# A change to a kernel

A Trainium2 kernel in raw Bass. Each change is traced through the code before it is run; then its result is given, and at the end why.

## The inputs

From the reference program:

~~~python
kernel_name = 'mk_prb_d1_jaxref_r8_1775c2'
~~~

The reference program's inputs, by name, type and shape:

~~~text
L0_attn_hidden_states: float32 [8, 256, 128]
L0_attn_Wq: float32 [128, 128]
L0_attn_Wf: float32 [128, 128]
L0_attn_Wi: float32 [128, 128]
L0_attn_g_weight: float32 [128]
L0_attn_Wo: float32 [128, 128]
L0_ffn_centroids: float32 [8, 128]
L0_ffn_Wp: float32 [128, 128]
L0_ffn_bp: float32 [128]
L0_ffn_W1: float32 [8, 128, 512]
L0_ffn_b1: float32 [8, 512]
L0_ffn_W2: float32 [8, 512, 128]
L0_ffn_b2: float32 [8, 128]
~~~

## The kernel

This version passes the check below. Parts that the changes do not touch are left out, as marked.

~~~python
from contextlib import ExitStack
import numpy as np
import concourse.bass as bass
from concourse import mybir
F32 = mybir.dt.float32
F32R = mybir.dt.float32r
I32 = mybir.dt.int32
U32 = mybir.dt.uint32
ALU = mybir.AluOpType
ACT = mybir.ActivationFunctionType
AX = mybir.AxisListType
P = 128
def gla_and_routed_experts(
    nc: bass.Bass,
    x_in: bass.AP,
    wq_in: bass.AP,
    wf_in: bass.AP,
    wi_in: bass.AP,
    gw_in: bass.AP,
    wo_in: bass.AP,
    cent_in: bass.AP,
    wp_in: bass.AP,
# ... lines 23 to 28 left out
):
    BATCH, T, D = x_in.shape
    H = 8
    DK = D // H
    E, _, F = w1_in.shape
    N = BATCH * T
    NB = N // P
    GB = 2
    G = BATCH // GB
    GT = GB * T
    BPG = GT // P
    TOPK = 2
    TILES = (N * TOPK + E * (P - 1)) // P
    FC = F // P
    RING = 4
    BANK = 512
    TP = T + 2
    LN_EPS = RMS_EPS = 1e-5
    MAX_NORM, BALL_EPS, NORM_CAP = 0.95, 1e-7, 0.99
    ARG_MIN = float(np.float32(1.0) + np.float32(BALL_EPS))
    FAR = 1e30
    RSQRT_GUESS = float(0x5F3759DF)
    NEWTON = 3
    RMS_STEPS = 3 + 3 * NEWTON
    QUERIES_AT = 3
    DIFFERENCES_AT = (1, 4, 7)
    ROUTING_EACH = 2
    RANK_AT = 9
    ON_POOL = (9, 11, 13)
    WARM = 20
    QSCALE = float(DK) ** -0.5
    assert D == P and GB == 2 and GT == BANK and F == BANK and TILES == 39 and DK * H == D
    ROWS_OUT = TOPK * N
    xs_dram = nc.dram_tensor("rows_by_expert", (TILES * P, D + 1), F32).ap()
    ys_dram = nc.dram_tensor("expert_rows_out", (ROWS_OUT, D), F32).ap()
    with ExitStack() as ctx:
        def sb(name, shape, dt=F32):
            return ctx.enter_context(nc.sbuf_tensor(name, shape, dt))
        def sem(name):
            return ctx.enter_context(nc.semaphore(name))
        pair = [ctx.enter_context(nc.psum_tensor(f"pair{i}", [P, GB, BANK], F32)) for i in range(2)]
        bank = [pair[i // 2][:, i % 2, :] for i in range(4)]
        bank += [ctx.enter_context(nc.psum_tensor(f"bank{i}", [P, BANK], F32)) for i in range(4, 8)]
        x_sb = sb("x_sb", [P, NB, D])
        xn = sb("xn", [P, NB, D + 1])
        xn_t = sb("xn_t", [P, G, GT])
        acc = x_sb
        stats = sb("stats", [P, NB, 6])
# ... lines 77 to 79 left out
        halves = sb("halves", [P, NB])
        wq = sb("wq", [P, D])
        wf = sb("wf", [P, D])
        wi = sb("wi", [P, D])
        wp = sb("wp", [P, D])
        wo = sb("wo", [P, D])
        gwo = sb("gwo", [P, D])
        gw = sb("gw", [P, 1])
        bp = sb("bp", [P, 1])
        w1 = sb("w1", [P, E, F])
        w2 = sb("w2", [P, E, FC * D])
        b1_rows = sb("b1_rows", [E * FC, P])
        b1 = sb("b1", [P, E, FC])
        b2 = sb("b2", [P, E, D])
        ident = sb("ident", [P, P])
        ones = sb("ones", [P, P])
        before = sb("before", [P, P])
        head_ones = sb("head_ones", [P, D])
        spread = sb("spread", [P, DK, D], F32R)
        gather = sb("gather", [P, DK, D])
        no_rows = sb("no_rows", [P, D + 1])
        iota_e = sb("iota_e", [P, E])
        iota_e8 = sb("iota_e8", [P, E])
        tile_row = sb("tile_row", [1, TILES])
        not_first = sb("not_first", [P, E, NB])
        q_t = sb("q_t", [P, G, GT])
        gate = sb("gate", [P, BATCH, TP])
        v_t = sb("v_t", [P, BATCH, TP + 1])
        dv_f = sb("dv_f", [P, 2, GB, TP])
        dv_hi = sb("dv_hi", [P, BATCH, TP], F32R)
        dv_lo = sb("dv_lo", [P, BATCH, TP], F32R)
        sig_q = sb("sig_q", [P, 2, GT])
        state = sb("state", [P, 4, GB, TP])
        qstate = sb("qstate", [P, 2, GT])
        q_v = sb("q_v", [P, GT])
        o_t = sb("o_t", [P, GT])
        o_sq = sb("o_sq", [P, GT])
        norm2 = sb("norm2", [P, BPG])
        rms = sb("rms", [P, 3, BPG])
        xp_t = sb("xp_t", [P, 2, GT])
        xp_sq = sb("xp_sq", [P, NB, D])
        xnorm = sb("xnorm", [P, NB])
        cent = sb("cent", [E, D])
        cent_sq = sb("cent_sq", [E, D])
        cent_p = sb("cent_p", [E, D])
        cent_s = sb("cent_s", [E, 4])
        cp_t = sb("cp_t", [P, E])
# ... lines 127 to 151 left out
        xs_t = [sb(f"xs_t{i}", [P, P]) for i in range(2)]
        hg = [xn_t[:, i, :] for i in range(RING)]
        hb = [sb(f"hb{i}", [P, F]) for i in range(2)]
        yb = [sb(f"yb{i}", [P, D]) for i in range(RING)]
        y_rows = sb("y_rows", [P, TOPK, NB, D])
        spread_f = y_rows[:, 0, :, :]
        s_x = [sem(f"s_x{g}") for g in range(G)]
        s_wproj = sem("s_wproj")
        s_wexp = sem("s_wexp")
        s_wo = sem("s_wo")
        s_cent = sem("s_cent")
        s_const = sem("s_const")
        s_zero = sem("s_zero")
        s_zfill = sem("s_zfill")
# ... lines 166 to 170 left out
        s_fp = sem("s_fp")
        s_ip = sem("s_ip")
        s_qp = sem("s_qp")
# ... lines 174 to 176 left out
        s_rp = sem("s_rp")
        s_gate = sem("s_gate")
        s_v = sem("s_v")
        s_sigq = sem("s_sigq")
        s_q = sem("s_q")
        s_dvf = sem("s_dvf")
        s_dvh = sem("s_dvh")
        s_dvl = sem("s_dvl")
        s_gwo = sem("s_gwo")
        s_cp = sem("s_cp")
        s_cpt = sem("s_cpt")
        s_cpe = sem("s_cpe")
        s_route = sem("s_route")
        s_rank = sem("s_rank")
        s_pos = sem("s_pos")
        s_ended = sem("s_ended")
# ... lines 193 to 199 left out
        s_red = sem("s_red")
        s_qsum = sem("s_qsum")
        s_qv = sem("s_qv")
        s_ot = sem("s_ot")
# ... lines 204 to 231 left out
        LAG = 3
        ROUNDS = (TILES - LAG) // RING
        assert ROUNDS * RING + LAG == TILES
        def multiplied(n):
            if isinstance(n, int) and n < DK:
                if n in ON_POOL:
                    return s_qs_pool, ON_POOL.index(n) + 1
                return s_qs, n + 1 - len([m for m in ON_POOL if m < n])
            return s_qs, n + 1 - len(ON_POOL)
# ... lines 241 to 243 left out
        def _(sp):
            for g in range(G):
                sp.dma_start(x_sb[:, g * BPG:(g + 1) * BPG, :], x_rows[:, g * BPG:(g + 1) * BPG, :]).then_inc(s_x[g], 16)
                if g == 0:
                    sp.dma_start(cent[:], cent_in).then_inc(s_cent, 16)
            sp.dma_start(b1_rows[:], b1_in.rearrange("e (c p) -> (e c) p", p=P)).then_inc(s_b1in, 16)
            sp.wait_ge(s_zero, 1)
            sp.dma_start(xs_dram.rearrange("(n p) d -> p n d", p=P),
                         no_rows[:].unsqueeze(1).to_broadcast([P, TILES, D + 1])).then_inc(s_zfill, 16)
            sp.dma_start(wo[:], wo_in).then_inc(s_wo, 16)
            sp.dma_start(gw[:], gw_in.rearrange("(p o) -> p o", o=1)).then_inc(s_wo, 16)
            sp.dma_start(w1[:], w1_in.rearrange("e d f -> d e f")).then_inc(s_wexp, 16)
# ... lines 256 to 259 left out
            def load_rows(t, u):
                sp.dma_start(xs[u][:], xs_dram[bass.ds(t * P, P), :]).then_inc(s_xs[u], 16)
# ... lines 262 to 277 left out
            for g in range(G):
                for k in range(TOPK):
                    sp.dma_start(y_rows[:, k, g * BPG:(g + 1) * BPG, :], ys_rows[:, k, g * BPG:(g + 1) * BPG, :]).then_inc(s_yg[g], 16)
            def store(first, last):
                sp.dma_start(out_rows[:, first:last, :], acc[:, first:last, :]).then_inc(s_out, 16)
            for g in range(G - 1):
                sp.wait_ge(s_fin, g + 1)
# ... lines 285 to 291 left out
        def _(pool):
            step = [0]
            def link(ins):
                step[0] += 1
                ins.then_inc(s_const, 1)
                pool.wait_ge(s_const, step[0])
            nc.gpsimd.memset(ones[:], 1.0).then_inc(s_const, 1)
            step[0] += 1
            link(nc.gpsimd.memset(ident[:], 0.0))
            link(nc.gpsimd.affine_select(out=ident[:], in_=ident[:], compare_op=ALU.not_equal, fill=1.0,
                                         base=0, pattern=[[-1, P]], channel_multiplier=1))
            link(nc.gpsimd.memset(v_t[:, :, 0:1], 0.0))
            link(nc.gpsimd.memset(v_t[:, :, T + 1:TP + 1], 0.0))
            link(nc.gpsimd.memset(gate[:, :, 0:1], 0.0))
            link(nc.gpsimd.memset(gate[:, :, T + 1:TP], 0.0))
            link(nc.gpsimd.memset(no_rows[:, 0:D], 0.0))
            nc.gpsimd.memset(no_rows[:, D:D + 1].bitcast(I32), ROWS_OUT).then_inc(s_zero, 1)
            link(nc.gpsimd.affine_select(out=before[:], in_=ones[:], compare_op=ALU.is_gt, fill=0.0,
                                         base=0, pattern=[[1, P]], channel_multiplier=-1))
            link(nc.gpsimd.iota(iota_e[:], [[1, E]], base=0, channel_multiplier=0, allow_small_or_imprecise_dtypes=True))
            link(nc.gpsimd.iota(iota_e8[:], [[1, E]], base=E, channel_multiplier=0, allow_small_or_imprecise_dtypes=True))
            link(nc.gpsimd.iota(tile_row[:], [[P, TILES]], base=0, channel_multiplier=0, allow_small_or_imprecise_dtypes=True))
            link(nc.gpsimd.memset(not_first[:], 1.0))
            link(nc.gpsimd.memset(not_first[:, :, 0], 0.0))
            ho = head_ones[:].rearrange("p (h d) -> p h d", h=H)
            link(nc.gpsimd.affine_select(out=ho, in_=ones[:].rearrange("p (h d) -> p h d", h=H), compare_op=ALU.is_ge,
                                         fill=0.0, base=0, pattern=[[-DK, H], [0, DK]], channel_multiplier=1))
            link(nc.gpsimd.affine_select(out=ho, in_=ho, compare_op=ALU.is_ge,
                                         fill=0.0, base=DK - 1, pattern=[[DK, H], [0, DK]], channel_multiplier=-1))
            link(nc.gpsimd.affine_select(out=gather[:].rearrange("p j (h d) -> p j h d", h=H),
                                         in_=ho.unsqueeze(1).to_broadcast([P, DK, H, DK]),
                                         compare_op=ALU.is_equal, fill=0.0, base=0,
                                         pattern=[[1, DK], [0, H], [-1, DK]], channel_multiplier=0))
            link(nc.gpsimd.memset(spread_f, 0.0))
            link(nc.gpsimd.affine_select(out=spread[:].rearrange("p j (h d) -> p j h d", h=H),
                                         in_=spread_f.rearrange("p j (h d) -> p j h d", h=H),
                                         compare_op=ALU.not_equal, fill=1.0, base=0,
                                         pattern=[[-1, DK], [-DK, H], [0, DK]], channel_multiplier=1))
            def differences(g):
                bs = slice(g * GB, (g + 1) * GB)
                pool.wait_ge(s_v, g + 1)
                nc.gpsimd.tensor_tensor(dv_f[:, g % 2], v_t[:, bs, 0:TP], v_t[:, bs, 1:TP + 1], ALU.subtract).then_inc(s_dvf, 1)
                pool.wait_ge(s_dvf, g + 1)
                pool.wait_ge(s_dvh, g + 1)
                nc.gpsimd.tensor_tensor(dv_lo[:, bs, :], dv_f[:, g % 2], dv_hi[:, bs, :].bitcast(F32), ALU.subtract).then_inc(s_dvl, 1)
            differences(0)
            for j in range(DK):
                if j in ON_POOL:
                    pool.wait_ge(s_q, 1)
                    pool.wait_ge(s_scan, j + 1)
                    pool.wait_ge(s_red, j - 1)
                    nc.gpsimd.tensor_tensor(qstate[:, j % 2].rearrange("p (b t) -> p b t", b=GB), state[:, j % 4, :, 1:T + 1],
                                            q_t[:, 0, :].rearrange("p (b t) -> p b t", b=GB), ALU.mult).then_inc(s_qs_pool, 1)
                if j in DIFFERENCES_AT:
                    differences(DIFFERENCES_AT.index(j) + 1)
            pool.wait_ge(s_xn, G)
            for k in range(TOPK):
                if k > 0:
                    pool.wait_ge(s_sent, 16 * k * NB)
                nc.gpsimd.iota(xn[:, :, D].bitcast(I32), [[P, NB]], base=k * N, channel_multiplier=1).then_inc(s_ids, 1)
                pool.wait_ge(s_ids, k + 1)
                if k == 0:
                    pool.wait_ge(s_pos, 1)
                    pool.wait_ge(s_zfill, 16)
                for n in range(NB):
                    nc.gpsimd.indirect_dma_start(
                        out=xs_dram, out_offset=bass.IndirectOffsetOnAxis(ap=pos[:, k, n:n + 1], axis=0),
                        in_=xn[:, n, :], in_offset=None).then_inc(s_sent, 16)
            pool.wait_ge(s_ended, 1)
            half = E // 2
            while half:
# ... lines 363 to 369 left out
            def return_rows(t, u):
                pool.wait_ge(s_yb, t + 1)
                pool.reg_add(limit, last_row, 0)
                nc.gpsimd.indirect_dma_start(
                    out=ys_dram, out_offset=bass.IndirectOffsetOnAxis(ap=place_y[u][:, 0:1], axis=0),
                    in_=yb[u][:], in_offset=None, bounds_check=pool.snap(limit, min_val=0, max_val=ROWS_OUT - 1), oob_is_err=False).then_inc(s_ys[u], 16)
            with pool.Fori(0, ROUNDS) as i:
                for u in range(RING):
                    return_rows(RING * i + u, u)
            for t in range(RING * ROUNDS, TILES):
                return_rows(t, t % RING)
            pool.wait_ge(s_acc, G - 1)
            for g in range(G):
                ns = slice(g * BPG, (g + 1) * BPG)
                pool.wait_ge(s_ysc, g + 1)
                nc.gpsimd.tensor_tensor(y_rows[:, 0, ns, :], y_rows[:, 0, ns, :], y_rows[:, 1, ns, :], ALU.add).then_inc(s_ysum, 1)
                pool.wait_ge(s_ysum, g + 1)
                nc.gpsimd.tensor_tensor(acc[:, ns, :], acc[:, ns, :], y_rows[:, 0, ns, :], ALU.add).then_inc(s_fin, 1)
        IDENT, EDGES, CONSTS = 3, 7, 19
        TURN_BANK = (0, 1, 2, 3)
        PP_BANK = (6, 4, 6, 4)
        I_F_Q_BANKS = ((3, 4, 5),) + ((6, 6, 6),) * (G - 1)
        @block.scalar
        def _(act):
            act.dma_start(wi[:], wi_in).then_inc(s_wproj, 16)
            act.dma_start(wf[:], wf_in).then_inc(s_wproj, 16)
            act.dma_start(wq[:], wq_in).then_inc(s_wproj, 16)
            act.dma_start(wp[:], wp_in).then_inc(s_wproj, 16)
            act.dma_start(bp[:], bp_in.rearrange("(p o) -> p o", o=1)).then_inc(s_wproj, 16)
            def channel_major(g):
                act.wait_ge(s_xtp, g + 1)
                nc.scalar.copy(xn_t[:, g, :], bank[TURN_BANK[g]][:]).then_inc(s_xnt, 1)
            def routing_projection(g):
                act.wait_ge(s_wproj, 16 * 5)
                act.wait_ge(s_pp, g + 1)
                if g >= 2:
                    act.wait_ge(s_rp, g - 1)
                nc.scalar.activation(xp_t[:, g % 2], bank[PP_BANK[g]][:], ACT.Identity, bias=bp[:, 0:1]).then_inc(s_xp, 1)
            def token_norms(g):
                act.wait_ge(s_xpt, g + 1)
                for j in range(BPG):
                    n = g * BPG + j
                    last = nc.scalar.activation(xp_sq[:, n, :], bank[5][:, j * D:(j + 1) * D], ACT.Square, accum_out=xnorm[:, n:n + 1])
                last.then_inc(s_xnorm, 1)
            def attention_projections(g):
                bs = slice(g * GB, (g + 1) * GB)
                b_i, b_f, b_q = I_F_Q_BANKS[g]
                act.wait_ge(s_ip, g + 1)
                if g == 0:
                    act.wait_ge(s_const, EDGES)
                nc.scalar.copy(v_t[:, bs, 1:T + 1], bank[b_i][:].rearrange("p (b t) -> p b t", b=GB)).then_inc(s_v, 1)
                act.wait_ge(s_fp, g + 1)
                nc.scalar.activation(gate[:, bs, 1:T + 1], bank[b_f][:].rearrange("p (b t) -> p b t", b=GB),
                                     ACT.Sigmoid).then_inc(s_gate, 1)
                act.wait_ge(s_dvf, g + 1)
                nc.scalar.copy(dv_hi[:, bs, :], dv_f[:, g % 2]).then_inc(s_dvh, 1)
                act.wait_ge(s_qp, g + 1)
                if g >= 2:
                    act.wait_ge(s_q, g - 1)
                nc.scalar.activation(sig_q[:, g % 2], bank[b_q][:], ACT.Sigmoid).then_inc(s_sigq, 1)
            channel_major(0)
            attention_projections(0)
            routing_projection(0)
            channel_major(1)
            channel_major(2)
            routing_projection(1)
            token_norms(0)
            channel_major(3)
            routing_projection(2)
            token_norms(1)
            routing_projection(3)
            token_norms(2)
            token_norms(3)
            act.wait_ge(s_wo, 32)
            nc.scalar.activation(gwo[:], wo[:], ACT.Copy, scale=gw[:, 0:1]).then_inc(s_gwo, 1)
            def attention(g):
                act.wait_ge(s_turned, g + 1)
                for j in range(BPG):
                    last = nc.scalar.activation(o_sq[:, j * D:(j + 1) * D], bank[6][:, j * D:(j + 1) * D], ACT.Square,
                                                accum_out=norm2[:, j:j + 1])
                last.then_inc(s_ms, 1)
            def turn(s, u):
                act.wait_ge(s_tr, s + 1)
                nc.scalar.copy(xs_t[u % 2][:], bank[5 - u % 2][:, 0:P]).then_inc(s_xst, 1)
            def gelu(t, u):
                act.wait_ge(s_hb, t + 1)
                nc.scalar.activation(hg[u], hb[u % 2][:], ACT.Gelu).then_inc(s_hg, 1)
            for g in range(1, G):
                attention_projections(g)
            with act.Fori(1, G - 1) as g:
                attention(g - 1)
            turn(0, 0)
            turn(1, 1)
            gelu(0, 0)
            act.wait_ge(s_l1, 1)
            turn(2, 2)
            attention(G - 2)
            gelu(1, 1)
            def steps(i):
                for u in range(RING):
                    s = RING * i + LAG + u
                    act.wait_ge(s_l1, s - 1)
                    turn(s, (LAG + u) % RING)
                    if not isinstance(s, int) or s > 4:
                        act.wait_ge(s_l2, s - 4)
                    gelu(s - 1, (LAG + u - 1) % RING)
            steps(0)
            with act.Fori(1, ROUNDS) as i:
                steps(i)
            act.wait_ge(s_l2, TILES - 4)
            gelu(TILES - 1, (TILES - 1) % RING)
            for g in range(G):
                act.wait_ge(s_yg[g], 16 * TOPK)
                for k in range(TOPK):
                    for n in range(g * BPG, (g + 1) * BPG):
# ... lines 485 to 488 left out
        def _(pe):
            pe.wait_ge(s_const, 1)
            for _ in range(WARM):
                nc.tensor.matmul(bank[5][:, 0:P], ones[:], ones[:], start=True, stop=True)
            pe.wait_ge(s_const, IDENT)
            def turn_group(g):
                pe.wait_ge(s_xn, g + 1)
                for j in range(BPG):
                    last = nc.tensor.transpose(bank[TURN_BANK[g]][:, j * P:(j + 1) * P], xn[:, g * BPG + j, 0:D], ident[:])
                last.then_inc(s_xtp, 1)
            def distances(g):
                pe.wait_ge(s_xp, g + 1)
                if g == 0:
                    pe.wait_ge(s_q, 1)
                else:
                    pe.wait_ge(s_xnorm, g)
# ... lines 505 to 507 left out
                for j in range(BPG):
                    c = (g * BPG + j) * E
                    last = nc.tensor.matmul(bank[7][:, c:c + E], xp_t[:, g % 2, j * P:(j + 1) * P], cp_t[:], start=True, stop=True)
                last.then_inc(s_rp, 1)
            turn_group(0)
            pe.wait_ge(s_cp, 1)
            nc.tensor.transpose(bank[7][:, 0:E], cent_p[:], ident[0:E, 0:E]).then_inc(s_cpe, 1)
            pe.wait_ge(s_cpt, 1)
            nc.tensor.matmul(bank[7][:, E:2 * E], ones[:], cp_sq[:], start=True, stop=True).then_inc(s_cpe, 1)
            pe.wait_ge(s_b1in, 16)
            nc.tensor.transpose(bank[7][:, 2 * E:2 * E + E * FC], b1_rows[:], ident[0:E * FC, 0:E * FC]).then_inc(s_b1t, 1)
            pe.wait_ge(s_wproj, 16 * 5)
            pe.wait_ge(s_xnt, 1)
            for w, b, done in zip((wi, wf, wq), I_F_Q_BANKS[0], (s_ip, s_fp, s_qp)):
                nc.tensor.matmul(bank[b][:], w[:], xn_t[:, 0, :], start=True, stop=True).then_inc(done, 1)
            def routing_product(g):
                pe.wait_ge(s_xnt, g + 1)
                nc.tensor.matmul(bank[PP_BANK[g]][:], wp[:], xn_t[:, g, :], start=True, stop=True).then_inc(s_pp, 1)
            routing_product(0)
            turn_group(1)
            turn_group(2)
            pe.wait_ge(s_v, 1)
            routing_product(1)
            pe.wait_ge(s_b1, 1)
            distances(0)
            pe.wait_ge(s_gate, 1)
            turn_group(3)
            routing_product(2)
            distances(1)
            routing_product(3)
            def projections():
                for g in range(1, G):
                    for w, b, done, used, n in zip((wi, wf, wq), I_F_Q_BANKS[g], (s_ip, s_fp, s_qp), (s_q, s_v, s_gate), (g, g + 1, g + 1)):
                        pe.wait_ge(used, n)
                        nc.tensor.matmul(bank[b][:], w[:], xn_t[:, g, :], start=True, stop=True).then_inc(done, 1)
                        yield
            def ranks():
                pe.wait_ge(s_route, 1)
                pe.wait_ge(s_qv, 1)
                chosen = r_big[9][:].rearrange("p n e -> p (n e)")
                nc.tensor.matmul(bank[5][:, 0:NB * E], before[:], chosen, start=True, stop=True)
                nc.tensor.matmul(bank[5][:, NB * E:2 * NB * E], ones[:], chosen, start=True, stop=True).then_inc(s_rank, 1)
            def spread_v(g, j, done=s_vb):
                for b in range(GB):
                    rows = [d[:, bass.ds(g * GB + b, 1), :].rearrange("p o t -> p (o t)") for d in (dv_hi, dv_lo)]
                    ps = bank[2 * (j % 2) + b][:, BANK - TP:BANK] if b == 0 else bank[2 * (j % 2) + b][:, 0:TP]
                    nc.tensor.matmul(ps, spread[:, j, :], rows[0], start=True, stop=False)
                    last = nc.tensor.matmul(ps, spread[:, j, :], rows[1], start=False, stop=True)
                last.then_inc(done, 1)
            def project():
                for j in range(BPG):
                    last = nc.tensor.transpose(bank[6][:, j * D:(j + 1) * D], o_t[:, j * P:(j + 1) * P], ident[:])
                last.then_inc(s_turned, 1)
                for j in range(BPG):
                    last = nc.tensor.matmul(bank[7][:, j * D:(j + 1) * D], o_t[:, j * P:(j + 1) * P], gwo[:],
                                            start=True, stop=True)
                last.then_inc(s_att, 1)
            later = projections()
            def attention(g, first, last):
                def sum_q():
                    nc.tensor.matmul(bank[5][:], head_ones[:], q_t[:, bass.ds(g, 1), :].rearrange("p o t -> p (o t)"),
                                     start=True, stop=True).then_inc(s_qsum, 1)
                if not first:
                    sum_q()
                for j in range(DK):
                    if j + 3 < DK or not last:
                        if first and j + 3 == DK:
                            pe.wait_ge(s_dvl, G)
                        pe.wait_ge(s_scan, g * DK + j + 2)
                        if j + 3 < DK:
                            spread_v(g, j + 3)
                        else:
                            spread_v(g + 1, j + 3 - DK)
                    pe.wait_ge(*multiplied(g * DK + j))
                    if j == 0 and not first:
                        pe.wait_ge(s_ot, g)
                    nc.tensor.matmul(bank[4][:], gather[:, j, :], qstate[:, j % 2], start=(j == 0),
                                     stop=(j == DK - 1)).then_inc(s_red, 1)
                    if j == 2 and not first and not last:
                        pe.wait_ge(s_ot, g)
                        project()
                    if first and j == 0:
                        pe.wait_ge(s_xnorm, G)
                        sum_q()
                    if first:
                        next(later, None)
                    if j == RANK_AT and first:
                        ranks()
            pe.wait_ge(s_const, CONSTS)
            pe.wait_ge(s_dvl, 1)
            spread_v(0, 0)
# ... lines 599 to 601 left out
            distances(3)
            pe.wait_ge(s_scan, 1)
            spread_v(0, 2)
            attention(0, True, False)
            pe.wait_ge(s_pos, 1)
            pe.wait_ge(s_q, G)
            pe.wait_ge(s_gwo, 1)
            with pe.Fori(1, G - 1) as g:
                attention(g, False, False)
            def turn(s, u):
                nc.tensor.transpose(bank[5 - u % 2][:, 0:P], xs[u][:, 0:D], ident[:]).then_inc(s_tr, 1)
            def layer1(t, u):
                pe.wait_ge(s_xst, t + 1)
                pe.wait_ge(s_w1, t + 1)
                for c in range(FC):
                    last = nc.tensor.matmul(bank[2 + u % 2][:, c * P:(c + 1) * P], w1_now[u % 2][:, c * P:(c + 1) * P],
                                            xs_t[u % 2][:], start=True, stop=True)
                last.then_inc(s_l1, 1)
            def layer2(t, u, e):
                pe.wait_ge(s_hg, t + 1)
                for c in range(FC):
                    last = nc.tensor.matmul(bank[u % 2][:, 0:D], hg[u][:, c * P:(c + 1) * P],
                                            w2[:, bass.ds(e, 1), c * D:(c + 1) * D].rearrange("p o f -> p (o f)"),
                                            start=(c == 0), stop=(c == FC - 1))
                last.then_inc(s_l2, 1)
            def experts(t, n):
                regs = [pe.alloc_register(f"expert_{k}_{next(serial)}") for k in range(n)]
                pe.load(regs, own[0:1, bass.ds(t, n)])
                return [pe.snap(r, min_val=0, max_val=E - 1) for r in regs]
# ... lines 631 to 633 left out
            turn(0, 0)
            pe.wait_ge(s_ot, G - 1)
            pe.wait_ge(s_xs[1], 16)
            turn(1, 1)
# ... lines 638 to 669 left out
            attention(G - 1, False, True)
            pe.wait_ge(s_ot, G)
            project()
        @block.vector
        def _(dve):
            chain = [0]
            def link(ins):
                chain[0] += 1
                ins.then_inc(s_dve, 1)
                dve.wait_ge(s_dve, chain[0])
            V = nc.vector
            def rsqrt(y, x, t):
                yield V.tensor_scalar(t.bitcast(I32), x.bitcast(I32), 1, None, ALU.logical_shift_right)
                yield V.tensor_scalar(y.bitcast(I32), t.bitcast(I32), -1.0, RSQRT_GUESS, ALU.mult, ALU.add)
                for _ in range(NEWTON):
                    yield V.tensor_tensor(t, y, y, ALU.mult)
                    yield V.scalar_tensor_tensor(out=t, in0=t, scalar=-0.5, in1=x, op0=ALU.mult, op1=ALU.mult)
                    yield V.scalar_tensor_tensor(out=y, in0=t, scalar=1.5, in1=y, op0=ALU.add, op1=ALU.mult)
            def layernorm(first, last, between):
                for g in range(first, last):
                    dve.wait_ge(s_x[g], 16)
# ... lines 691 to 709 left out
            def settled(ins):
                chain[0] += 1
                ins.then_inc(s_dve, 1)
                return chain[0]
# ... lines 714 to 748 left out
            def queries(g):
                dve.wait_ge(s_sigq, g + 1)
                V.scalar_tensor_tensor(out=q_t[:, g, :], in0=bank[I_F_Q_BANKS[g][2]][:], scalar=QSCALE, in1=sig_q[:, g % 2],
                                       op0=ALU.mult, op1=ALU.mult).then_inc(s_q, 1)
            fill = centroids()
            layernorm(0, 1, fill)
# ... lines 755 to 758 left out
            def tok(i):
                return r_tok[i][:].unsqueeze(2).to_broadcast([P, NB, E])
            def exp(a):
                return a[:].unsqueeze(1).to_broadcast([P, NB, E])
# ... lines 763 to 874 left out
            def places(hot):
# ... lines 876 to 889 left out
                SH = P.bit_length() - 1
# ... lines 891 to 919 left out
                V.tensor_tensor(own_f[:], pad_f[0:1, 1, :].unsqueeze(1).to_broadcast([1, TILES, E]),
                                tile_row[:].unsqueeze(2).to_broadcast([1, TILES, E]), ALU.is_le).then_inc(s_ended, 1)
            def scans(g, j):
                n = g * DK + j
                dve.wait_ge(s_vb, n + 1)
                if not isinstance(n, int) or n >= 4:
                    dve.wait_ge(*multiplied(n - 4))
                V.tensor_tensor_scan(state[:, j % 4].rearrange("p b t -> p (b t)"),
                                     gate[:, bass.ds(g * GB, GB), :].rearrange("p b t -> p (b t)"),
                                     pair[j % 2][:].rearrange("p b t -> p (b t)")[:, BANK - TP:BANK + TP], 0.0, ALU.mult, ALU.add).then_inc(s_scan, 1)
            def times_q(g, j):
                n = g * DK + j
                dve.wait_ge(s_scan, n + 1)
                if not isinstance(n, int) or n >= 2:
                    dve.wait_ge(s_red, n - 1)
                V.tensor_tensor(qstate[:, j % 2].rearrange("p (b t) -> p b t", b=GB), state[:, j % 4, :, 1:T + 1],
                                q_t[:, bass.ds(g, 1), :].rearrange("p o (b t) -> p (o b) t", b=GB),
                                ALU.mult).then_inc(s_qs, 1)
            def finish(g):
                done = RMS_STEPS * g
                dve.wait_ge(s_ms, g + 1)
                V.tensor_scalar(rms[:, 0, :], norm2[:], 1.0 / D, RMS_EPS, ALU.mult, ALU.add).then_inc(s_rms, 1)
                yield
                dve.wait_ge(s_rms, done + 1)
                for k, ins in enumerate(rsqrt(rms[:, 1, :], rms[:, 0, :], rms[:, 2, :])):
                    ins.then_inc(s_rms, 1)
                    yield
                    dve.wait_ge(s_rms, done + k + 2)
                dve.wait_ge(s_att, g + 1)
                for j in range(BPG):
                    if j > 0:
                        yield
                    n = bass.ds(g * BPG + j, 1)
                    ins = V.scalar_tensor_tensor(out=acc[:, n, :].rearrange("p o d -> p (o d)"), in0=bank[7][:, j * D:(j + 1) * D],
                                                 scalar=rms[:, 1, j:j + 1], in1=x_sb[:, n, :].rearrange("p o d -> p (o d)"),
                                                 op0=ALU.mult, op1=ALU.add)
                    if isinstance(g, int) and g == G - 1 and j == BPG // 2 - 1:
                        ins.then_inc(s_half, 1)
                ins.then_inc(s_acc, 1)
            def add_up(g):
                dve.wait_ge(s_red, (g + 1) * DK)
                dve.wait_ge(s_qv, g + 1)
                V.tensor_tensor(o_t[:], bank[4][:], q_v[:], ALU.add).then_inc(s_ot, 1)
            def attention(g, first, last, between, start, each):
                for j in range(DK):
                    if j + 1 < DK:
                        scans(g, j + 1)
                    elif not last:
                        if first:
                            dve.wait_ge(s_gate, G)
                        scans(g + 1, 0)
                    if j == 0 and not first and not last:
                        add_up(g - 1)
                    if j >= start:
                        for _ in range(each):
                            next(between, None)
                    if not first or j not in ON_POOL:
                        times_q(g, j)
                    if first and j % 3 == 0 and QUERIES_AT <= j < QUERIES_AT + 3 * (G - 1):
                        queries((j - QUERIES_AT) // 3 + 1)
                    if j >= start:
                        for _ in range(each):
                            next(between, None)
                    if j == 1:
                        if not first:
                            dve.wait_ge(s_ot, g)
                        dve.wait_ge(s_qsum, g + 1)
                        V.tensor_tensor(q_v[:].rearrange("p (b t) -> p b t", b=GB), bank[5][:].rearrange("p (b t) -> p b t", b=GB),
                                        v_t[:, bass.ds(g * GB, GB), 2:T + 2], ALU.mult).then_inc(s_qv, 1)
                for _ in between:
                    pass
            dve.wait_ge(s_gate, 1)
            scans(0, 0)
            attention(0, True, False, routing(), 0, ROUTING_EACH)
            dve.wait_ge(*multiplied(ON_POOL[-1]))
            with dve.Fori(1, G - 1) as g:
                attention(g, False, False, finish(g - 1), 4, 1)
            def take_weights(t, u, e):
                V.tensor_copy(w1_now[u % 2][:], w1[:, bass.ds(e, 1), :].rearrange("p o f -> p (o f)")).then_inc(s_w1, 1)
            def take_places(t, u):
                V.tensor_copy(place[u][:], xs[u][:, D:D + 1].bitcast(U32)).then_inc(s_place, 1)
            def bias1(t, u, e):
                dve.wait_ge(s_l1, t + 1)
                V.tensor_tensor(hb[u % 2][:].rearrange("p (c t) -> p c t", c=FC), bank[2 + u % 2][:].rearrange("p (c t) -> p c t", c=FC),
                                b1[:, bass.ds(e, 1), :].rearrange("p o c -> p (o c)").unsqueeze(2).to_broadcast([P, FC, P]),
                                ALU.add).then_inc(s_hb, 1)
            def bias2(t, u, e):
                dve.wait_ge(s_place, t + 1)
                V.tensor_copy(place_y[u][:], place[u][:])
                dve.wait_ge(s_l2, t + 1)
                V.tensor_tensor(yb[u][:], bank[u % 2][:, 0:D], b2[:, bass.ds(e, 1), :].rearrange("p o f -> p (o f)"), ALU.add).then_inc(s_yb, 1)
            def experts(t, n):
                regs = [dve.alloc_register(f"expert_{k}_{next(serial)}") for k in range(n)]
                dve.load(regs, own[0:1, bass.ds(t, n)])
                return [dve.snap(r, min_val=0, max_val=E - 1) for r in regs]
# ... lines 1015 to 1027 left out
            def between(i):
                if isinstance(i, int):
                    next(last_finish, None)
# ... lines 1031 to 1065 left out
_INS = ["L0_attn_hidden_states", "L0_attn_Wq", "L0_attn_Wf", "L0_attn_Wi", "L0_attn_g_weight", "L0_attn_Wo",
        "L0_ffn_centroids", "L0_ffn_Wp", "L0_ffn_bp", "L0_ffn_W1", "L0_ffn_b1", "L0_ffn_W2", "L0_ffn_b2"]
def kernel(**inputs):
# ... lines 1069 to 1074 left out
    for name in _INS:
        a = _np.ascontiguousarray(inputs[name])
        arrays[f"in_{name}_dram"] = a
        args.append(nc.dram_tensor(f"in_{name}_dram", a.shape, _mybir.dt.from_np(a.dtype), kind="ExternalInput").ap())
    shape = inputs["L0_attn_hidden_states"].shape
    args.append(nc.dram_tensor("out_0_dram", shape, _mybir.dt.float32, kind="ExternalOutput").ap())
# ... lines 1081 to 1084 left out
~~~

## The check

Each version is built for the chip and then run in the instruction-level simulator with its race detector on. The run must end, and the outputs must be finite and agree with the reference within bounds. A version can fail by a data race, a semaphore race, a deadlock, NaN or inf, wrong values, a read of memory that it has not written, or a refusal by the build. The simulator fills memory that was never written with NaN and refuses most reads of bytes that still belong to an earlier tile.

## Change 1, to the kernel above

~~~diff
--- before.py
+++ after.py
@@ -49,6 +49,8 @@
     FAR = 1e30
     RSQRT_GUESS = float(0x5F3759DF)
     NEWTON = 3
+    QUAD = 4
+    QUADS = DK // QUAD
     RMS_STEPS = 3 + 3 * NEWTON
     QUERIES_AT = 3
     DIFFERENCES_AT = (1, 4, 7)
@@ -84,6 +86,7 @@
         wp = sb("wp", [P, D])
         wo = sb("wo", [P, D])
         gwo = sb("gwo", [P, D])
+        gwo_q = wo
         gw = sb("gw", [P, 1])
         bp = sb("bp", [P, 1])
         w1 = sb("w1", [P, E, F])
@@ -96,7 +99,8 @@
         before = sb("before", [P, P])
         head_ones = sb("head_ones", [P, D])
         spread = sb("spread", [P, DK, D], F32R)
-        gather = sb("gather", [P, DK, D])
+        head_of = sb("head_of", [P, H])
+        gather = sb("gather", [P, QUADS, QUAD * H])
         no_rows = sb("no_rows", [P, D + 1])
         iota_e = sb("iota_e", [P, E])
         iota_e8 = sb("iota_e8", [P, E])
@@ -110,7 +114,7 @@
         dv_lo = sb("dv_lo", [P, BATCH, TP], F32R)
         sig_q = sb("sig_q", [P, 2, GT])
         state = sb("state", [P, 4, GB, TP])
-        qstate = sb("qstate", [P, 2, GT])
+        qstate = sb("qstate", [P, 2 * QUAD, GT])
         q_v = sb("q_v", [P, GT])
         o_t = sb("o_t", [P, GT])
         o_sq = sb("o_sq", [P, GT])
@@ -155,6 +159,8 @@
         yb = [sb(f"yb{i}", [P, D]) for i in range(RING)]
         y_rows = sb("y_rows", [P, TOPK, NB, D])
         spread_f = y_rows[:, 0, :, :]
+        def by_quad(a):
+            return a.rearrange("p (h q c) -> p c q h", h=H, c=QUAD)
         s_x = [sem(f"s_x{g}") for g in range(G)]
         s_wproj = sem("s_wproj")
         s_wexp = sem("s_wexp")
@@ -183,6 +189,7 @@
         s_dvh = sem("s_dvh")
         s_dvl = sem("s_dvl")
         s_gwo = sem("s_gwo")
+        s_gwp = sem("s_gwp")
         s_cp = sem("s_cp")
         s_cpt = sem("s_cpt")
         s_cpe = sem("s_cpe")
@@ -313,20 +320,22 @@
             link(nc.gpsimd.iota(tile_row[:], [[P, TILES]], base=0, channel_multiplier=0, allow_small_or_imprecise_dtypes=True))
             link(nc.gpsimd.memset(not_first[:], 1.0))
             link(nc.gpsimd.memset(not_first[:, :, 0], 0.0))
-            ho = head_ones[:].rearrange("p (h d) -> p h d", h=H)
-            link(nc.gpsimd.affine_select(out=ho, in_=ones[:].rearrange("p (h d) -> p h d", h=H), compare_op=ALU.is_ge,
-                                         fill=0.0, base=0, pattern=[[-DK, H], [0, DK]], channel_multiplier=1))
-            link(nc.gpsimd.affine_select(out=ho, in_=ho, compare_op=ALU.is_ge,
-                                         fill=0.0, base=DK - 1, pattern=[[DK, H], [0, DK]], channel_multiplier=-1))
-            link(nc.gpsimd.affine_select(out=gather[:].rearrange("p j (h d) -> p j h d", h=H),
-                                         in_=ho.unsqueeze(1).to_broadcast([P, DK, H, DK]),
-                                         compare_op=ALU.is_equal, fill=0.0, base=0,
-                                         pattern=[[1, DK], [0, H], [-1, DK]], channel_multiplier=0))
+            link(nc.gpsimd.affine_select(out=head_of[:], in_=ones[:, 0:H], compare_op=ALU.is_ge,
+                                         fill=0.0, base=0, pattern=[[-DK, H]], channel_multiplier=1))
+            link(nc.gpsimd.affine_select(out=head_of[:], in_=head_of[:], compare_op=ALU.is_ge,
+                                         fill=0.0, base=DK - 1, pattern=[[DK, H]], channel_multiplier=-1))
+            link(nc.gpsimd.tensor_copy(head_ones[:].rearrange("p (r h) -> p r h", h=H),
+                                       head_of[:].unsqueeze(1).to_broadcast([P, DK, H])))
+            link(nc.gpsimd.memset(gather[:], 0.0))
+            for q in range(QUADS):
+                link(nc.gpsimd.tensor_copy(gather[:, q, q * H:(q + 1) * H], head_of[:]))
             link(nc.gpsimd.memset(spread_f, 0.0))
-            link(nc.gpsimd.affine_select(out=spread[:].rearrange("p j (h d) -> p j h d", h=H),
-                                         in_=spread_f.rearrange("p j (h d) -> p j h d", h=H),
-                                         compare_op=ALU.not_equal, fill=1.0, base=0,
-                                         pattern=[[-1, DK], [-DK, H], [0, DK]], channel_multiplier=1))
+            for q in range(QUADS):
+                js = slice(q * QUAD, (q + 1) * QUAD)
+                link(nc.gpsimd.affine_select(out=spread[:, js, :].rearrange("p c (h k) -> p c h k", h=H),
+                                             in_=spread_f[:, js, :].rearrange("p c (h k) -> p c h k", h=H),
+                                             compare_op=ALU.not_equal, fill=1.0, base=-q * H,
+                                             pattern=[[-QUADS * H, QUAD], [-1, H], [0, DK]], channel_multiplier=1))
             def differences(g):
                 bs = slice(g * GB, (g + 1) * GB)
                 pool.wait_ge(s_v, g + 1)
@@ -339,8 +348,8 @@
                 if j in ON_POOL:
                     pool.wait_ge(s_q, 1)
                     pool.wait_ge(s_scan, j + 1)
-                    pool.wait_ge(s_red, j - 1)
-                    nc.gpsimd.tensor_tensor(qstate[:, j % 2].rearrange("p (b t) -> p b t", b=GB), state[:, j % 4, :, 1:T + 1],
+                    pool.wait_ge(s_red, j // QUAD - 1)
+                    nc.gpsimd.tensor_tensor(qstate[:, j % (2 * QUAD)].rearrange("p (b t) -> p b t", b=GB), state[:, j % 4, :, 1:T + 1],
                                             q_t[:, 0, :].rearrange("p (b t) -> p b t", b=GB), ALU.mult).then_inc(s_qs_pool, 1)
                 if j in DIFFERENCES_AT:
                     differences(DIFFERENCES_AT.index(j) + 1)
@@ -385,7 +394,7 @@
                 nc.gpsimd.tensor_tensor(y_rows[:, 0, ns, :], y_rows[:, 0, ns, :], y_rows[:, 1, ns, :], ALU.add).then_inc(s_ysum, 1)
                 pool.wait_ge(s_ysum, g + 1)
                 nc.gpsimd.tensor_tensor(acc[:, ns, :], acc[:, ns, :], y_rows[:, 0, ns, :], ALU.add).then_inc(s_fin, 1)
-        IDENT, EDGES, CONSTS = 3, 7, 19
+        IDENT, EDGES, CONSTS = 3, 7, 27
         TURN_BANK = (0, 1, 2, 3)
         PP_BANK = (6, 4, 6, 4)
         I_F_Q_BANKS = ((3, 4, 5),) + ((6, 6, 6),) * (G - 1)
@@ -442,6 +451,8 @@
             token_norms(3)
             act.wait_ge(s_wo, 32)
             nc.scalar.activation(gwo[:], wo[:], ACT.Copy, scale=gw[:, 0:1]).then_inc(s_gwo, 1)
+            act.wait_ge(s_gwp, 1)
+            nc.scalar.copy(gwo_q[:], bank[6][:, 0:D]).then_inc(s_gwo, 1)
             def attention(g):
                 act.wait_ge(s_turned, g + 1)
                 for j in range(BPG):
@@ -518,8 +529,9 @@
             nc.tensor.transpose(bank[7][:, 2 * E:2 * E + E * FC], b1_rows[:], ident[0:E * FC, 0:E * FC]).then_inc(s_b1t, 1)
             pe.wait_ge(s_wproj, 16 * 5)
             pe.wait_ge(s_xnt, 1)
-            for w, b, done in zip((wi, wf, wq), I_F_Q_BANKS[0], (s_ip, s_fp, s_qp)):
-                nc.tensor.matmul(bank[b][:], w[:], xn_t[:, 0, :], start=True, stop=True).then_inc(done, 1)
+            wi_q = by_quad(wi[:])
+            for w, b, done in zip((wi_q, wf[:], wq[:]), I_F_Q_BANKS[0], (s_ip, s_fp, s_qp)):
+                nc.tensor.matmul(bank[b][:], w, xn_t[:, 0, :], start=True, stop=True).then_inc(done, 1)
             def routing_product(g):
                 pe.wait_ge(s_xnt, g + 1)
                 nc.tensor.matmul(bank[PP_BANK[g]][:], wp[:], xn_t[:, g, :], start=True, stop=True).then_inc(s_pp, 1)
@@ -537,9 +549,9 @@
             routing_product(3)
             def projections():
                 for g in range(1, G):
-                    for w, b, done, used, n in zip((wi, wf, wq), I_F_Q_BANKS[g], (s_ip, s_fp, s_qp), (s_q, s_v, s_gate), (g, g + 1, g + 1)):
+                    for w, b, done, used, n in zip((wi_q, wf[:], wq[:]), I_F_Q_BANKS[g], (s_ip, s_fp, s_qp), (s_q, s_v, s_gate), (g, g + 1, g + 1)):
                         pe.wait_ge(used, n)
-                        nc.tensor.matmul(bank[b][:], w[:], xn_t[:, g, :], start=True, stop=True).then_inc(done, 1)
+                        nc.tensor.matmul(bank[b][:], w, xn_t[:, g, :], start=True, stop=True).then_inc(done, 1)
                         yield
             def ranks():
                 pe.wait_ge(s_route, 1)
@@ -559,9 +571,19 @@
                     last = nc.tensor.transpose(bank[6][:, j * D:(j + 1) * D], o_t[:, j * P:(j + 1) * P], ident[:])
                 last.then_inc(s_turned, 1)
                 for j in range(BPG):
-                    last = nc.tensor.matmul(bank[7][:, j * D:(j + 1) * D], o_t[:, j * P:(j + 1) * P], gwo[:],
+                    last = nc.tensor.matmul(bank[7][:, j * D:(j + 1) * D], o_t[:, j * P:(j + 1) * P], gwo_q[:],
                                             start=True, stop=True)
                 last.then_inc(s_att, 1)
+            def gather_quad(g, q, first):
+                for c in range(QUAD):
+                    pe.wait_ge(*multiplied(g * DK + q * QUAD + c))
+                if q == 0 and not first:
+                    pe.wait_ge(s_ot, g)
+                for c in range(QUAD):
+                    j = q * QUAD + c
+                    last = nc.tensor.matmul(bank[4][32 * c:32 * (c + 1), :], gather[:, q, :], qstate[:, j % (2 * QUAD)],
+                                            start=(q == 0), stop=(q == QUADS - 1), tile_position=(0, 32 * c))
+                last.then_inc(s_red, 1)
             later = projections()
             def attention(g, first, last):
                 def sum_q():
@@ -578,11 +600,8 @@
                             spread_v(g, j + 3)
                         else:
                             spread_v(g + 1, j + 3 - DK)
-                    pe.wait_ge(*multiplied(g * DK + j))
-                    if j == 0 and not first:
-                        pe.wait_ge(s_ot, g)
-                    nc.tensor.matmul(bank[4][:], gather[:, j, :], qstate[:, j % 2], start=(j == 0),
-                                     stop=(j == DK - 1)).then_inc(s_red, 1)
+                    if j % QUAD == QUAD - 1:
+                        gather_quad(g, j // QUAD, first)
                     if j == 2 and not first and not last:
                         pe.wait_ge(s_ot, g)
                         project()
@@ -606,6 +625,8 @@
             pe.wait_ge(s_pos, 1)
             pe.wait_ge(s_q, G)
             pe.wait_ge(s_gwo, 1)
+            nc.tensor.matmul(bank[6][:, 0:D], by_quad(ident[:]), gwo[:], start=True, stop=True).then_inc(s_gwp, 1)
+            pe.wait_ge(s_gwo, 2)
             with pe.Fori(1, G - 1) as g:
                 attention(g, False, False)
             def turn(s, u):
@@ -930,9 +951,9 @@
             def times_q(g, j):
                 n = g * DK + j
                 dve.wait_ge(s_scan, n + 1)
-                if not isinstance(n, int) or n >= 2:
-                    dve.wait_ge(s_red, n - 1)
-                V.tensor_tensor(qstate[:, j % 2].rearrange("p (b t) -> p b t", b=GB), state[:, j % 4, :, 1:T + 1],
+                if not isinstance(n, int) or n >= 2 * QUAD:
+                    dve.wait_ge(s_red, g * QUADS + j // QUAD - 1)
+                V.tensor_tensor(qstate[:, j % (2 * QUAD)].rearrange("p (b t) -> p b t", b=GB), state[:, j % 4, :, 1:T + 1],
                                 q_t[:, bass.ds(g, 1), :].rearrange("p o (b t) -> p (o b) t", b=GB),
                                 ALU.mult).then_inc(s_qs, 1)
             def finish(g):
@@ -957,7 +978,7 @@
                         ins.then_inc(s_half, 1)
                 ins.then_inc(s_acc, 1)
             def add_up(g):
-                dve.wait_ge(s_red, (g + 1) * DK)
+                dve.wait_ge(s_red, (g + 1) * QUADS)
                 dve.wait_ge(s_qv, g + 1)
                 V.tensor_tensor(o_t[:], bank[4][:], q_v[:], ALU.add).then_inc(s_ot, 1)
             def attention(g, first, last, between, start, each):
~~~

### Trace

1. The diff in order.
- Constants: `QUAD = 4`, `QUADS = 4` (DK is 16: `GT = 512`, `GB = 2`, D = 128, H = 8).
- `gwo_q = wo`: a second name for wo's bytes.
- `head_of` [128, 8] is new; `gather` shrinks to [128, 4, 32]; `qstate` grows from 2 to 8 slots of 512.
- `by_quad` permutes 128 columns; `s_gwp` is a new semaphore.
- Pool: the constants are rebuilt; the multiply for j in ON_POOL gets new slots and a new s_red wait.
- `CONSTS` 19 to 27.
- ACT: after gwo, a wait on `s_gwp` and a copy of bank 6 into gwo_q.
- PE: `wi_q` as the stationary operand; `gwo_q` in project; `gather_quad` in place of the per-j matmul, into bank 4 with tile positions; after attention(0), a permuting matmul into bank 6, then `s_gwo >= 2`.
- DVE: times_q and add_up count s_red in quads.

2. Constant count. Up to the second not_first memset the count stands at 14 (ones 1, ident 2-3, v_t 4-5, gate 6-7, no_rows 8, before 9, three iotas 10-12, not_first 13-14). head_of gives 15 and 16, head_ones 17, the gather memset 18, four copies 19-22, spread_f 23, four spread selects 24-27. `CONSTS = 27` matches. Each `link` waits on its own increment, so the in-place second select on head_of reads finished data.

3. Does the permutation agree end to end? `by_quad` puts original column 16h + 4q + c at position 32c + 8q + h. v_t therefore holds value j = 4q + c of head h on partition 32c + 8q + h. The spread select fills 1 where `-8q - 32c - h + p` is zero, that same partition. head_ones column 8r + h carries head h, and the position modulo 8 is h. gather has head_of in columns 8q to 8q+7, so `bank[4][32 * c:32 * (c + 1), :]` receives head h at 32c + 8q + h. For q = 0..3 the other columns are zero and add nothing. The mapping is consistent.

4. Can four accumulation groups be open in bank 4 together? Each c writes its own 32 partitions. The Trainium skill's PSUM page makes the zero region the bank times the written quadrants, so each `start=(q == 0)` clears only its own quadrant. The groups are independent. Output start 32c agrees with column position 32c; the stationary operand has K = 128, M = 32. Closed.

5. Is the qstate ring safe? Slot j % 8. At n = 8, slot 0 was last read by quad 0, and the wait is `g * QUADS + j // QUAD - 1` = 1. At n = 16 (g = 1, j = 0), slot 0 was last used at n = 8 in quad 2, whose increment is 3; the wait is 4 + 0 - 1 = 3. At n = 31, slot 7 was last used at n = 23 in quad 5, increment 6; the wait is 4 + 3 - 1 = 6. Pool at j = 9 waits for 1, at j = 13 for 2: quads 0 and 1, the right ones. add_up waits for 4(g + 1). These close.

6. Does gather_quad order its reads? It waits on `multiplied` for all four c, Pool's j = 9, 11, 13 included, before its matmuls; for q = 0 and not first it waits on `s_ot >= g`, so bank 4 has been read before being restarted. Scans wait on `multiplied(n - 4)`, which needs only the multiply, not the gather, so batching by four does not block the scans there.

7. The alias gwo_q = wo. wo's last reader is the ACT activation that makes gwo and increments s_gwo to 1. PE waits for 1, multiplies and increments s_gwp; ACT then overwrites wo and brings s_gwo to 2; PE waits for 2 before project. As an order on bytes this is sound. PE's write of bank 6 follows `pe.wait_ge(s_q, G)`, after the readers of the g = 3 projections. No race on bank 6.

8. Can ACT reach everything PE needs before s_gwp? ACT's program order is: token_norms(3); `act.wait_ge(s_wo, 32)`; the gwo activation; `act.wait_ge(s_gwp, 1)`; the copy; function definitions; then `for g in range(1, G): attention_projections(g)`. So projections 1, 2 and 3 on ACT all stand behind the wait for s_gwp. Only attention_projections(0) ran before it.

9. Who raises s_gwp? The one increment is on PE's `nc.tensor.matmul(bank[6][:, 0:D], by_quad(ident[:]), gwo[:], ...).then_inc(s_gwp, 1)`. It follows `attention(0, True, False)`, `pe.wait_ge(s_pos, 1)` and `pe.wait_ge(s_q, G)`. The value of s_q comes only from `queries(g)`, which first does `dve.wait_ge(s_sigq, g + 1)`. s_sigq values 2, 3 and 4 come from ACT's attention_projections(1..3), which step 8 places after the wait.

10. PE does not even reach that line. Inside attention(0), each j calls `next(later, None)`. At j = 0 the generator waits on s_q >= 1, met by queries(0), and issues wi for g = 1. At j = 1 it waits on s_v >= 2 before wf. s_v = 2 is the increment of `nc.scalar.copy(v_t[:, bs, 1:T + 1], ...)` in attention_projections(1), behind ACT's wait for s_gwp. PE holds at s_v = 1 and ACT at s_gwp = 0: a cycle.

11. Could another engine break it? Pool's differences(1) waits on s_v >= 2 as well, and DVE's scans wait on PE's s_vb; neither engine increments s_v or s_gwp. The printed ACT lines between the wait and the loop hold only definitions, and the left-out ACT lines lie after the final experts. No schedule frees it, since each engine keeps its program order of waits.

12. Legality of the new operands. `wi_q` and `by_quad(ident[:])` have partition plus three free dims, steps 1, 4 and 16; the skill's SBUF page describes 4-D operand patterns with the partitions from dim 0, which this keeps. Pool touches no PSUM in the new code. Whether the builder has a further check on a multi-dim stationary operand, the Trainium skill does not say. Growth is 12288 bytes for qstate minus 7680 for gather plus 32 for head_of, 4640 bytes per partition; the total cannot be formed with allocations left out.

13. Weighing. The arithmetic, rings, counts and alias close. The ACT wait on s_gwp placed ahead of attention_projections(1..3), against PE's need for their s_v and for s_q = 4, is a wait cycle on every schedule, met at j = 1 of the first group, before any output. The forecast is a deadlock; a build refusal of the new stationary patterns or tile positions is the lesser possibility.

Verdict before the run: it deadlocks (chance of passing: 3 in 100).

### Result

The version was refused by the build.

~~~text
AssertionError: matmul: the stationary operand (lhsT) lowers to [[128, 128], [1, 4], [4, 4], [16, 8]], which must be a [K, M] pattern with exactly one free dimension (got 4 dims including the partition dim); slice or rearrange lhsT so its free dims merge (the compiler back end: "RHS AP can only have one free dimension")
  line 1102, in kernel: gla_and_routed_experts(nc, *args)
  line 499, in gla_and_routed_experts: @block.tensor
  line 534, in _: nc.tensor.matmul(bank[b][:], w, xn_t[:, 0, :], start=True, stop=True).then_inc(done, 1)
~~~

## Trying a fix

The message says that lhsT lowers to `[1, 4], [4, 4], [16, 8]` after the partition entry `[128, 128]`, where one free dimension is allowed. `wi_q = by_quad(wi[:])` sets that pattern off: c steps 1, q steps 4, h steps 16, and these do not merge. Step 12 left this open. `by_quad(ident[:])` makes the same slip. Behind it waits the cycle of steps 8 to 10.

A repair has to supply contiguous operands. ACT copies wi into permuted columns before PE's first use. For wo, the row order can come from the load, 8 rows of wo and of gw at a time, since row 16h + 4q + c belongs on partition 32c + 8q + h. The permuting matmul, its copy and the cyclic wait then go. Scaling wo in place frees gwo's 512 bytes for the wi copy.

~~~diff
--- before.py
+++ after.py
@@ -86,5 +86,5 @@
         wp = sb("wp", [P, D])
         wo = sb("wo", [P, D])
-        gwo = sb("gwo", [P, D])
+        wi_p = sb("wi_p", [P, D])
         gwo_q = wo
         gw = sb("gw", [P, 1])
@@ -190,5 +190,5 @@
         s_dvl = sem("s_dvl")
         s_gwo = sem("s_gwo")
-        s_gwp = sem("s_gwp")
+        s_wip = sem("s_wip")
         s_cp = sem("s_cp")
         s_cpt = sem("s_cpt")
@@ -258,6 +258,11 @@
             sp.dma_start(xs_dram.rearrange("(n p) d -> p n d", p=P),
                          no_rows[:].unsqueeze(1).to_broadcast([P, TILES, D + 1])).then_inc(s_zfill, 16)
-            sp.dma_start(wo[:], wo_in).then_inc(s_wo, 16)
-            sp.dma_start(gw[:], gw_in.rearrange("(p o) -> p o", o=1)).then_inc(s_wo, 16)
+            wo_rows = wo_in.rearrange("(h q c) d -> c q h d", h=H, q=QUADS, c=QUAD)
+            gw_rows = gw_in.rearrange("(h q c o) -> c q h o", h=H, q=QUADS, c=QUAD, o=1)
+            for c in range(QUAD):
+                for q in range(QUADS):
+                    r = (c * QUADS + q) * H
+                    sp.dma_start(wo[r:r + H, :], wo_rows[c, q, :, :]).then_inc(s_wo, 16)
+                    sp.dma_start(gw[r:r + H, :], gw_rows[c, q, :, :]).then_inc(s_wo, 16)
             sp.dma_start(w1[:], w1_in.rearrange("e d f -> d e f")).then_inc(s_wexp, 16)
             sp.dma_start(w2[:].rearrange("p e (c d) -> p e c d", c=FC),
@@ -438,4 +443,9 @@
                 nc.scalar.activation(sig_q[:, g % 2], bank[b_q][:], ACT.Sigmoid).then_inc(s_sigq, 1)
             channel_major(0)
+            act.wait_ge(s_wproj, 16 * 5)
+            for c in range(QUAD):
+                last = nc.scalar.copy(wi_p[:, c * QUADS * H:(c + 1) * QUADS * H].rearrange("p (q h) -> p q h", h=H),
+                                      by_quad(wi[:])[:, c, :, :])
+            last.then_inc(s_wip, 1)
             attention_projections(0)
             routing_projection(0)
@@ -450,8 +460,6 @@
             token_norms(2)
             token_norms(3)
-            act.wait_ge(s_wo, 32)
-            nc.scalar.activation(gwo[:], wo[:], ACT.Copy, scale=gw[:, 0:1]).then_inc(s_gwo, 1)
-            act.wait_ge(s_gwp, 1)
-            nc.scalar.copy(gwo_q[:], bank[6][:, 0:D]).then_inc(s_gwo, 1)
+            act.wait_ge(s_wo, 32 * QUAD * QUADS)
+            nc.scalar.activation(gwo_q[:], wo[:], ACT.Copy, scale=gw[:, 0:1]).then_inc(s_gwo, 1)
             def attention(g):
                 act.wait_ge(s_turned, g + 1)
@@ -530,5 +538,6 @@
             pe.wait_ge(s_wproj, 16 * 5)
             pe.wait_ge(s_xnt, 1)
-            wi_q = by_quad(wi[:])
+            pe.wait_ge(s_wip, 1)
+            wi_q = wi_p[:]
             for w, b, done in zip((wi_q, wf[:], wq[:]), I_F_Q_BANKS[0], (s_ip, s_fp, s_qp)):
                 nc.tensor.matmul(bank[b][:], w, xn_t[:, 0, :], start=True, stop=True).then_inc(done, 1)
@@ -626,6 +635,4 @@
             pe.wait_ge(s_q, G)
             pe.wait_ge(s_gwo, 1)
-            nc.tensor.matmul(bank[6][:, 0:D], by_quad(ident[:]), gwo[:], start=True, stop=True).then_inc(s_gwp, 1)
-            pe.wait_ge(s_gwo, 2)
             with pe.Fori(1, G - 1) as g:
                 attention(g, False, False)
~~~

The stationary operand made from wi becomes a plain [128, 128] tile, the matmul with `by_quad(ident[:])` goes, and ACT no longer waits on PE between token_norms(3) and attention_projections(1), so the cycle is gone. The SBUF total does not grow. s_wo now ends at 32 DMAs times 16, 512, which the new wait counts. The risks are the strided four-byte gw loads and the tile positions in gather_quad, which the build had not yet reached. The mapping of step 3 is unchanged, so a pass is likelier than not. Chance of passing: 66 in 100.

The patched version was refused by the build.

~~~text
ValueError: Your last dimension for in_L0_attn_g_weight_dram ap.ap=[[16, 8]] isn't contiguous! This results in O(n) DMAs for 1 element each. Fix or silence with `dma_start(..., allow_slow_non_contiguous=True)` or `with nc.allow_non_contiguous_dma(reason=...)`, which add [1, 1] padding
  line 1109, in kernel: gla_and_routed_experts(nc, *args)
  line 250, in gla_and_routed_experts: @block.sync
  line 266, in _: sp.dma_start(gw[r:r + H, :], gw_rows[c, q, :, :]).then_inc(s_wo, 16)
~~~

### A second try, on top of the first

The run shows the refusal of `lhsT` gone: the build now stops earlier in the program, in `@block.sync`, at a fault that the first patch brought in. The message names `in_L0_attn_g_weight_dram` with `[[16, 8]]`: eight elements, 16 apart, at the gw load. `gw_rows[c, q, :, :]` has shape [8, 1]; its unit dimension gives no contiguous run, while the head step is 16, the old rows 16h + 4q + c. The wo load on the line before was accepted, since each of its rows is a run of 128.

Each partition's gw load needs a run of more than one element. Neighbours within a head are contiguous, so a pair can be loaded: columns 0 and 1 receive j - 1 and j, and for j = 0 columns 1 and 2 receive 0 and 1. Column 1 always holds the wanted weight.

~~~diff
--- before.py
+++ after.py
@@ -88,5 +88,5 @@
         wi_p = sb("wi_p", [P, D])
         gwo_q = wo
-        gw = sb("gw", [P, 1])
+        gw = sb("gw", [P, 3])
         bp = sb("bp", [P, 1])
         w1 = sb("w1", [P, E, F])
@@ -259,10 +259,13 @@
                          no_rows[:].unsqueeze(1).to_broadcast([P, TILES, D + 1])).then_inc(s_zfill, 16)
             wo_rows = wo_in.rearrange("(h q c) d -> c q h d", h=H, q=QUADS, c=QUAD)
-            gw_rows = gw_in.rearrange("(h q c o) -> c q h o", h=H, q=QUADS, c=QUAD, o=1)
+            gw_heads = gw_in.rearrange("(h j) -> h j", h=H)
             for c in range(QUAD):
                 for q in range(QUADS):
                     r = (c * QUADS + q) * H
                     sp.dma_start(wo[r:r + H, :], wo_rows[c, q, :, :]).then_inc(s_wo, 16)
-                    sp.dma_start(gw[r:r + H, :], gw_rows[c, q, :, :]).then_inc(s_wo, 16)
+                    j = q * QUAD + c
+                    low = max(j - 1, 0)
+                    at = low - j + 1
+                    sp.dma_start(gw[r:r + H, at:at + 2], gw_heads[:, low:low + 2]).then_inc(s_wo, 16)
             sp.dma_start(w1[:], w1_in.rearrange("e d f -> d e f")).then_inc(s_wexp, 16)
             sp.dma_start(w2[:].rearrange("p e (c d) -> p e c d", c=FC),
@@ -461,5 +464,5 @@
             token_norms(3)
             act.wait_ge(s_wo, 32 * QUAD * QUADS)
-            nc.scalar.activation(gwo_q[:], wo[:], ACT.Copy, scale=gw[:, 0:1]).then_inc(s_gwo, 1)
+            nc.scalar.activation(gwo_q[:], wo[:], ACT.Copy, scale=gw[:, 1:2]).then_inc(s_gwo, 1)
             def attention(g):
                 act.wait_ge(s_turned, g + 1)
~~~

Both sides of the gw load now end in a contiguous run of two, so the refusal should go without any flag. Every partition's column 1 is written by exactly one DMA, and the unwritten column is never read. The count stays at 32 DMAs and 512. gw grows by 8 bytes per partition, a small space risk. The build has still not shown that it takes the tile positions of gather_quad, and no run has tested its order against the other engines. Chance of passing: 70 in 100.

The patched version passed the check.

The run confirms that the build takes the new operands, both loads and the tile positions; the patched version was not run on a chip. "The run shows the refusal of `lhsT` gone" was premature: that build stopped in `@block.sync`, before the matmul. "Each partition's gw load needs a run of more than one element" is false: the kernel's `"(p o) -> p o"` load passes. The patch cures the fault, giving up the permuting matmul and two single loads. "A repair has to supply contiguous operands" is too strict: the message asks for exactly one free dimension and names no step. Moving ACT's wait behind the projections would have met the wait cycle alone and left the refusal.

## Why change 1 failed

Two dimensions of more than one element merge only where the outer step equals the inner step times its count. Here 4·4 is 16, not 1, and 16·8 is 128, not 4, so nothing merges; the one-dimension rule comes from the message. Before the change `w[:]` walked a whole tile at unit step. The second refusal's rule is also its message's: a DMA's last dimension must be contiguous, as gw's consecutive elements were, unless the code allows otherwise by the flags that the message names.

On a chip. The build refuses this version, so no program exists and nothing reaches a chip.

The trace in hindsight. The false step is 13, with its forecast of a deadlock. Step 12 counted "partition plus three free dims" for `wi_q` and `by_quad(ident[:])`, but set only the general 4-D operand pattern against them. It left a further check open, and step 13 ranked refusal as "the lesser possibility". A refusal, if it comes, precedes any deadlock, so the certainty of the cycle did not make a deadlock the likelier result. The passing kernel's printed stationary operands, such as `w[:]`, `spread[:, j, :]` and `ones[:]`, have one free dimension; this multi-dim form was new.

Steps 8 to 11 trace a second fault that the code supports, but no run tested it alone, since the build stopped first. Step 11's "hold only definitions" passes over the copy into `gwo_q`, which also stands behind the wait; the cycle is the same with it. The patched version lacks it: `s_gwp`, its wait and the copy into `gwo_q` are gone, because wo arrives in permuted row order.

To carry over. When a change passes a rearranged view as a matmul's stationary operand, write out its steps and counts and check that the free dims merge into one; if not, slice it, copy it or load the data so that one free dim is left. In raw Bass, a load that permutes needs a contiguous last dimension as well, or the flag that the message names. Settle a possible build refusal before forecasting a deadlock, since a refused program never runs.
